# A change to a kernel

A Trainium2 kernel in raw Bass. Each change is traced through the code before it is run; then its result is given, and at the end why.

## The kernel

This version passes the check below. Parts that the changes do not touch are left out, as marked.

~~~python
from contextlib import ExitStack
import concourse.bass as bass
from concourse import mybir
def build_program(nc, x, ln_w, ln_b, q_w, q_dw, kv_w, kv_dw, proj_w, temperature, w1, w3, w5, wd, wf, out):
    f32, f16, i32 = mybir.dt.float32, mybir.dt.float16, mybir.dt.int32
    ALU = mybir.AluOpType
    ACT = mybir.ActivationFunctionType
    AX = mybir.AxisListType
    B, C, H, W = x.shape
    P = 128
    HEADS, GROUPS = 8, 32
    CG = C // GROUPS
    KV = kv_w.shape[0]
    KC = KV // 2
    HD = C // HEADS
    CO = C + KV
    QK = C + KC
    EPS = 1e-5
    BANK = 512
    AR = BANK // W
    AT = H // AR
    AD = 4
    NP = CO + C
    DC = 6
    DK = CO // DC
    DM = 3 * DC
    BW = 129
    GR = 8
    GS = H // GR
    VP = 32
    SR = 8
    SS = H // SR
    SI = SR + 4
    WP = W + 4
    TAPS = 25
    XP = 2
    XL = SR * W // BANK
    YSCALE = 64.0
    WTOP = 4096.0
    KIND_TAPS = (2, 3, 3)
    KIND_AT = (0, 2, 5)
    TERMS = (((1, None), (3, None)), ((0, None), (2, 1), (4, 3)), ((0, 1), (2, 3), (4, None)))
    FOLD = [t for kind in TERMS for t in kind]
    HR = SR // 2
    HC = W // 2
    ROWS = [HR + t - 1 for t in KIND_TAPS]
    COLS = [HC + t - 1 for t in KIND_TAPS]
    OUTS = HR * HC
    MEM = [(0, 0), (1, 0), (2, 0), (0, 1), (0, 2), (1, 1), (2, 1), (1, 2), (2, 2)]
    TIME = [(0, 0), (0, 1), (0, 2), (1, 0), (2, 0), (1, 1), (1, 2), (2, 1), (2, 2)]
    PSBANK = dict(zip(TIME, (0, 1, 2, 3, 4, 5, 6, 7, 2)))
    AT_EL, PART_END = {}, 0
# ... lines 53 to 55 left out
    WIDE = AT_EL[(0, 1)]
    PLAIN = AT_EL[(1, 1)]
    HALF = (PART_END + 1) // 2
    TWO_ROWS = [(0, True), (2, True), (4, False), (5, True), (7, False)]
    LOWS = {}
# ... lines 61 to 66 left out
                            for rt in range(KIND_AT[rk], KIND_AT[rk] + KIND_TAPS[rk])]
    NLOW = len(TWO_ROWS) + 16
    ctx = ExitStack()
    with ctx:
        def sb(name, shape, dt=f32):
            return ctx.enter_context(nc.sbuf_tensor(name, shape, dt))
        START = 4
        counted = []
        def sem(name):
            counted.append(ctx.enter_context(nc.semaphore(name)))
            return counted[-1]
        def plain_sem(name):
            return ctx.enter_context(nc.semaphore(name))
        X = sb("X", [C, (H + 2 * XP) * W])
        Q = sb("Q", [P, CO, H])
        work = sb("work", [P, 6592])
        W16 = sb("W16", [P, (2 * 64 + NLOW) * C], f16)
        taps16 = lambda k: W16[:, k * 64 * C:(k + 1) * 64 * C].rearrange("p (r x c) -> p r x c", r=8, x=8)
        wh = taps16(0)
        wl = taps16(1)
        wp = W16[:, 2 * 64 * C:].rearrange("p (n c) -> p n c", c=C)
        W32 = W16[0:C].bitcast(f32)
        FOLDED_AT = (2 * 64 + NLOW) * C // 2 - 5 * 5 * C
        folded = W32[:, FOLDED_AT:].rearrange("p (y n) -> p y n", y=5)
        proj = sb("proj", [C, NP])
        V = sb("V", [P, 3, 3 * CO])
        band = sb("band", [P, BW])
        ident = sb("ident", [P, P])
        center = sb("center", [C, C])
        gmean = sb("gmean", [C, C])
        pT = sb("pT", [C, C])
        cbias = sb("cbias", [P, CO])
        stats = sb("stats", [C, AT, 6])
        small = sb("small", [P, 64])
        edge = sb("edge", [C, 4, SS])
        emask = sb("emask", [C, 2, SS])
        vr = sb("vr", [P, AD, AR])
        sd = sb("sd", [P, AD, AR])
        rr = sb("rr", [P, AD, AR])
        epsc = sb("epsc", [P, 1])
        amask = sb("amask", [C, KC])
        tsums = sb("tsums", [C, 4, AT // 2])
        ps = ctx.enter_context(nc.psum_tensor("ps", [P, 8, BANK], f32))
        sq = work[:, 0:2 * AR * C].rearrange("p (i r c) -> p i r c", i=2, r=AR)
        pq = work[:, 768:768 + 2 * AR * CO].rearrange("p (i r c) -> p i r c", i=2, r=AR)
        y1 = work[0:C, 4000:4000 + AD * BANK].rearrange("p (i n) -> p i n", i=AD)
        att = work[:, 0:4 * P]
        mblk = work[:, 4 * P:4 * P + 4 * C].rearrange("p (j c) -> p j c", j=4)
        junk = [work[0:C, a:a + BANK] for a in (900, 900 + BANK)]
        T = work[:, 1940:1940 + 2 * DM * BW].rearrange("p (i m x) -> p i m x", i=2, m=DM)
        vT = work[:, 1940:1940 + AT * P]
        S = work[:, 0:2 * GR * QK].rearrange("p (i r c) -> p i r c", i=2, r=GR)
        vs = work[:, 6040:6040 + 2 * GR * VP].rearrange("p (i r c) -> p i r c", i=2, r=GR)
        Qf = Q[:, :, :].rearrange("p c h -> p (c h)")
        halfs = lambda k: Qf[:, k * HALF:(k + 1) * HALF].bitcast(f16)
        hi = [halfs(i) for i in range(2)]
        hi2 = [halfs(2 + i) for i in range(2)]
        lo = [halfs(4 + i) for i in range(2)]
        low = halfs(6)[0:C]
        y2 = Qf[0:C, 7 * HALF:7 * HALF + SI * WP].rearrange("p (r w) -> p r w", w=WP)
        rsum = Qf[0:C, 7 * HALF + SI * WP:7 * HALF + (SI + ROWS[0]) * WP].rearrange("p (r w) -> p r w", w=WP)
        assert 7 * HALF + (SI + ROWS[0]) * WP <= CO * H
        csum = work[0:C, 0:SI * COLS[0]].rearrange("p (r w) -> p r w", w=COLS[0])
        rcsum = work[0:C, SI * COLS[0]:(SI + ROWS[0]) * COLS[0]].rearrange("p (r w) -> p r w", w=COLS[0])
        ob = work[0:C, 1920:1920 + SR * W]
        mid = [work[0:C, 4000 + i * OUTS:4000 + (i + 1) * OUTS] for i in range(3)]
        part_view = lambda t, part: t[:, AT_EL[part]:AT_EL[part] + ROWS[part[0]] * COLS[part[1]]] \
            .rearrange("p (r w) -> p r w", w=COLS[part[1]])
        def both(t, ck):
            a = AT_EL[1, ck]
            return t[:, a:a + 2 * ROWS[1] * COLS[ck]].rearrange("p (s r w) -> p s r w", s=2, w=COLS[ck])
        def plain_views(t):
            grid = y2.rearrange("p (k s) (j c) -> p c s k j", s=2, c=2)
            return [(both(t[0:C], 1 + c), grid[:, c]) for c in range(2)]
        def sum_views(t):
            grid = rsum.rearrange("p k (j c) -> p c k j", c=2)
            return [(part_view(t[0:C], (0, 1 + c)), grid[:, c]) for c in range(2)] + \
                   [(both(t[0:C], 0), csum.rearrange("p (k s) j -> p s k j", s=2)), (part_view(t[0:C], (0, 0)), rcsum)]
        raw5 = Qf[0:C, 0:2400]
        raw3 = Qf[0:C, 2400:2400 + 864]
        rawd = Qf[0:C, 3264:3264 + 864]
        raw1 = Qf[0:C, 4128:4128 + 96]
        rawf = Qf[0:C, 4224:4224 + 384]
        wfT = Qf[0:C, 4608:4608 + 384].rearrange("p (b c) -> p b c", b=4)
        rawdw = Qf[:, 7392:7392 + 9 * CO].rearrange("p (m d) -> p m d", d=3)
        turned = Qf[:, 5000:5000 + 3 * CO]
        rdiff = work[0:C, 0:4 * 5 * C].rearrange("p (k x c) -> p k x c", k=4, x=5)
        fastrow = [W32[:, a:a + 8 * C].rearrange("p (x c) -> p x c", x=8) for a in (3 * 4 * C, 64 * C)]
        qw = Qf[0:C, 8700:8700 + 96]
        kvw = Qf[0:KV, 8796:8796 + 96]
        pw = Qf[0:C, 8892:8892 + 96]
        wT = Qf[0:C, 9000:9000 + CO]
        wTs = Qf[0:C, 9150:9150 + CO]
        lnbb = Qf[0:C, 9300:9300 + P]
        res = Qf[:, 9500:9500 + 3 * 43].rearrange("p (k i) -> p k i", k=3)
        onesr = Qf[0:1, 9700:9700 + P]
        def col(i, n=C):
            return small[0:n, i:i + 1]
        LNW, LNB, TEMP, MEAN, VAR, MG, DEV, VG, RSTD, SA, SBI, AMAX, POW, WSC, OSC, DIAG, RN, NMX, DEN, RDEN, RES0 = range(21)
        GMAX, FMAX = 25, 26
        def pair(name):
            return [sem(name + "0"), sem(name + "1")]
        s_w = plain_sem("weights_loaded")
        UG = 4
        s_first = [plain_sem("first_rows_loaded%d" % k) for k in range(SS // UG)]
        s_x = pair("rows_loaded")
        s_pool0 = plain_sem("constants_made")
        s_pt = plain_sem("setup_products")
        s_dv = plain_sem("setup_vector_steps")
        s_fold = plain_sem("setup_scalar_steps")
        s_fmax = plain_sem("largest_folded_weights")
        s_V = plain_sem("depthwise_taps_turned")
        s_split = plain_sem("weight_split_steps")
        s_st = sem("image_vector_steps")
        s_pst = sem("image_products")
        s_exp = sem("softmax_exponentials")
        s_y1 = sem("normed_tile")
        s_pa = sem("projected_tile")
        s_sq = sem("squared_tile")
        s_vr = sem("variance_sum")
        s_sd = sem("deviation_of_tile")
        s_rr = sem("rstd_of_tile")
        s_sqrt = sem("square_roots")
        s_pq = sem("scaled_tile")
        s_q = sem("stored_tile")
        s_T = sem("band_matrices")
        s_dw = sem("depthwise_chunk")
        s_qd = sem("stored_chunk")
        s_S = pair("gram_strip")
        s_vs = pair("value_strip")
        s_g = pair("gram_products")
        s_vt = pair("value_transposed")
        s_vc = pair("value_copied")
        s_o = sem("attention_tile")
        s_x1 = sem("x1_tile")
        s_bn = sem("tile_statistics")
        s_xs = sem("x1_tile_sums")
        s_y2 = sem("normed_rows")
        s_rs = sem("row_sums")
        s_sum = sem("all_sums")
        s_h = sem("high_parts")
        s_l = sem("low_parts")
        s_ext = pair("parts_placed")
        s_extlo = pair("low_parts_placed")
        EXT, EXTLO = 4 * 16, 5 * 16
        NPLACES = 24
        s_cv = sem("convolved_part")
        s_m0 = sem("shared_part_copied")
        s_mid = sem("partial_outputs")
        s_res = sem("residual_added")
        s_out = sem("output_written")
        SV = 10
        s_wt = plain_sem("weights_placed")
        NLOADS = 13
        N_RES, N_AMAX, N_GMAX, N_WSC = 7, 8, 10, 14
        N_COPIES = 4
        N_TURNED = 3 * (3 + 2)
        N_SPLIT = 4 + 8 * (8 + 2) + 1
        NPOOL = 22
        N_MEAN, N_VG, N_AFF = 1, 4, 7
        N_DIAG, N_SCALED, N_NMX, N_ATT, N_MBLK = (N_AFF + k for k in (4, 6, 9, 11, 15))
        N_TILES = N_MBLK + 5
        NST, NPST = N_TILES + N_AFF + 4, 6
        block = ctx.enter_context(nc.Block())
        class Steps:
            def __init__(self, s, base=0):
                self.s, self.base, self.n = s, base, 0
            def done(self, ins):
                ins.then_inc(self.s, 1)
                self.n += 1
            def value(self):
                return self.base + self.n
        @block.sync
        def _(sync):
            loads = [
                (qw, q_w), (kvw, kv_w), (pw, proj_w),
                (raw1, w1.rearrange("m c a b -> m (c a b)")),
                (raw3, w3.rearrange("m c a b -> m (c a b)")),
                (raw5, w5.rearrange("m c a b -> m (c a b)")),
                (rawd, wd.rearrange("m c a b -> m (c a b)")),
                (rawf, wf.rearrange("m c a b -> m (c a b)")),
                (col(LNW), ln_w.rearrange("(c o) -> c o", o=1)),
                (col(LNB), ln_b.rearrange("(c o) -> c o", o=1)),
                (col(TEMP), bass.AP(tensor=temperature.tensor, offset=0, ap=[[1, HEADS], [0, HD], [1, 1]])),
                (rawdw[:, 0:3 * C, :].rearrange("p m d -> p (m d)"),
                 bass.AP(tensor=q_dw.tensor, offset=0, ap=[[0, P], [1, 9 * C]])),
                (rawdw[:, 3 * C:3 * CO, :].rearrange("p m d -> p (m d)"),
                 bass.AP(tensor=kv_dw.tensor, offset=0, ap=[[0, P], [1, 9 * KV]])),
            ]
            for s_ in counted:
# ... lines 257 to 260 left out
            def load_rows(image, m, loaded):
                sync.dma_start(X[:, bass.ds(m * SR * W + XP * W, SR * W)] if not isinstance(m, int) else
                               X[:, (m * SR + XP) * W:((m + 1) * SR + XP) * W],
                               x[image, :, m * SR:(m + 1) * SR, :].rearrange("o c h w -> (o c) (h w)")).then_inc(loaded, 16)
# ... lines 265 to 268 left out
            for k, (rt, second) in enumerate(TWO_ROWS):
                for row in range(1 + second):
                    for ct in range(2):
                        q = 2 * row + ct
                        places.append((wp[32 * q:32 * q + 32, k, :], wh[64:C, rt + row, ct, :]))
            for ck in (1, 2):
                for q in range(3):
# ... lines 276 to 280 left out
            def place_low(b, m, i):
                for steps, start, end in ((2, PLAIN, PART_END), (6, 0, PLAIN)):
                    sync.wait_ge(s_h, (b * SS + m) * 6 + steps + START)
                    sync.dma_start(hi2[i][0:C, start:end], hi[i][0:C, start:end]).then_inc(s_ext[i], 16)
                sync.wait_ge(s_l, (b * SS + m) * 6 + 6 + START)
                copies = [(hi[i][C:P], 0, 0, 0, PART_END), (hi2[i][C:P], 32, 0, 0, PART_END),
                          (lo[i][0:32], 64, 0, 0, PART_END), (lo[i][32:64], 64, 1, 0, PART_END - 1),
                          (lo[i][64:96], 64, COLS[0], 0, WIDE), (lo[i][96:P], 64, COLS[0] + 1, 0, WIDE),
                          (lo[i][64:96], 64, 2, WIDE, PART_END - 2)]
                for k, (dst, channel, shift, start, end) in enumerate(copies):
                    sync.dma_start(dst[:, start:end], low[channel:channel + 32, start + shift:end + shift]) \
                        .then_inc(s_ext[i] if k < 2 else s_extlo[i], 16)
            with sync.Fori(0, B) as b:
                place_low(b, 0, 0)
                place_low(b, 1, 1)
                for m in range(SS):
                    i = m % 2
                    with sync.If(b < B - 1):
                        sync.wait_ge(s_res, b * SS + m + 1 + START)
                        sync.wait_ge(s_y2, (b * SS + min(m + 1, SS - 1) + 1) * 3 + START)
                        load_rows(bass.ds((b + 1) % B, 1), m, s_x[i])
                    sync.wait_ge(s_mid, (b * SS + m + 1) * SV + START)
                    sync.dma_start(out[bass.ds(b, 1), :, m * SR:(m + 1) * SR, :].rearrange("o c h w -> (o c) (h w)"),
                                   ob).then_inc(s_out, 16)
                    if m < SS - 2:
# ... lines 306 to 308 left out
        def _(pool):
            n = [0]
            def link(ins):
                n[0] += 1
                ins.then_inc(s_pool0, 1)
                pool.wait_ge(s_pool0, n[0])
# ... lines 315 to 336 left out
            link(pool.affine_select(out=m3[:, 0, :], in_=m3[:, 0, :], compare_op=ALU.is_ge, fill=-1e30, base=C // 2 - 1,
                                    pattern=[[0, KC // 2]], channel_multiplier=-1))
            link(pool.affine_select(out=m3[:, 1, :], in_=m3[:, 1, :], compare_op=ALU.is_ge, fill=-1e30, base=-(C // 2),
                                    pattern=[[0, KC // 2]], channel_multiplier=1))
            link(pool.memset(emask[:], 1.0))
            link(pool.memset(emask[:, 0, 0:1], 0.0))
# ... lines 343 to 362 left out
            def split_weights():
                split = Steps(s_split)
                def step(ins):
                    split.done(ins)
                    pool.wait_ge(s_split, split.value())
# ... lines 368 to 388 left out
                assert split.n == N_SPLIT
            with pool.Fori(0, B) as b:
                with pool.Fori(0, AT // 2) as t2:
                    for i in range(2):
                        pool.wait_ge(s_pq, b * AT + t2 * 2 + i + 1 + START)
                        pool.tensor_tensor(Q[:, :, bass.ds((t2 * 2 + i) * AR, AR)].rearrange("p c r -> p r c"), pq[:, i],
                                           cbias[:].unsqueeze(1).broadcast_to([P, AR, CO]), ALU.add).then_inc(s_q, 1)
                with pool.If(b < 1):
                    pool.wait_ge(s_q, AT + START)
                    split_weights()
                with pool.Fori(0, SS) as m:
                    pool.wait_ge(s_mid, (b * SS + m) * SV + 6 + START)
                    pool.tensor_tensor(ob, ob, X[:, bass.ds(m * SR * W + XP * W, SR * W)], ALU.add).then_inc(s_res, 1)
        @block.tensor
        def _(pe):
            setup = Steps(s_pt)
            mm, tr = nc.tensor.matmul, nc.tensor.transpose
            idc = ident[0:C, 0:C]
            pe.wait_ge(s_w, NLOADS * 16)
# ... lines 408 to 413 left out
            pe.wait_ge(s_dv, 4)
            setup.done(mm(ps[0:C, 2, 0:CO], center[:], wTs, start=True, stop=True))
            setup.done(mm(ps[:, 3, 0:CO], lnbb, wT, start=True, stop=True))
            k3, k5, kd = (a.rearrange("m (c t) -> m c t", c=C) for a in (raw3, raw5, rawd))
            for t in range(TAPS):
# ... lines 419 to 428 left out
                for m, (w, br) in enumerate(terms):
                    last = mm(ps[0:C, (4 + t // 5) % 8, t % 5 * C:(t % 5 + 1) * C], w, wfT[:, br, :],
                              start=m == 0, stop=m == len(terms) - 1)
                if t % 5 == 4:
                    setup.done(last)
            pe.wait_ge(s_dv, N_AMAX)
            setup.done(tr(ps[0:1, 1, 0:C], col(AMAX), idc))
            pe.wait_ge(s_dv, N_GMAX)
            pe.wait_ge(s_fold, N_COPIES)
            setup.done(mm(ps[0:C, 2, 0:1], onesr[0:1, 0:C], small[0:1, GMAX:GMAX + 1], start=True, stop=True))
            pe.wait_ge(s_fold, N_COPIES + 5)
            def keep_warm(bank, count):
                for _ in range(count):
                    mm(ps[:, bank, 0:P], ident[:], ident[:], start=True, stop=True)
            def group_means(st, first):
                pe.wait_ge(s_st, first + N_MEAN + START)
                st.done(mm(ps[0:C, 7, 0:1], gmean[:], col(MEAN), start=True, stop=True))
                keep_warm(0, 4)
                pe.wait_ge(s_st, first + N_VG + START)
                st.done(mm(ps[0:C, 7, 0:1], gmean[:], col(VG), start=True, stop=True))
            with pe.Fori(0, B) as b:
                st = Steps(s_pst, b * NPST)
                pe.wait_ge(s_m0, b * SS + START)
                keep_warm(0, 12)
                group_means(st, b * NST)
                keep_warm(0, 9)
                with pe.Fori(0, AT // AD) as t4:
                    for i in range(AD):
                        n = b * AT + t4 * AD + i
                        pe.wait_ge(s_y1, n + 1 + START)
                        pe.wait_ge(s_pq, n + 1 - AD + START)
                        for r in range(AR):
                            last = mm(ps[:, 2 * i + r // 2, r % 2 * 256:r % 2 * 256 + NP], y1[:, i, r * W:(r + 1) * W],
                                      proj[:], start=True, stop=True)
                        last.then_inc(s_pa, 1)
                pe.wait_ge(s_pq, b * AT + AT - AD + 1 + START)
                keep_warm(0, 27)
                with pe.Fori(0, DK // 2) as k2:
                    for i in range(2):
                        n = b * DK + k2 * 2 + i
                        pe.wait_ge(s_q, (b + 1) * AT + START)
                        pe.wait_ge(s_T, n + 1 + START)
                        pe.wait_ge(s_qd, n - 1 + START)
                        for c in range(DC):
                            o = ps[:, 4 + 2 * i + c // 3, c % 3 * H:(c % 3 + 1) * H]
                            src = Q[:, bass.ds((k2 * 2 + i) * DC + c, 1), :].rearrange("p o h -> p (o h)")
                            mm(o, T[:, i, 3 * c + 1, 0:W], src, start=True, stop=False)
                            mm(o[:, 1:H], T[:, i, 3 * c, 0:W], src[:, 0:H - 1], start=False, stop=False)
                            last = mm(o[:, 0:H - 1], T[:, i, 3 * c + 2, 0:W], src[:, 1:H], start=False, stop=True)
                        last.then_inc(s_dw, 1)
                def gram(g2, first):
                    for i in range(2):
                        n = b * (GS // 2) + g2
                        pe.wait_ge(s_S[i], n + 1 + START)
                        for r in range(GR):
                            last = mm(ps[0:QK, 0, 0:QK], S[:, i, r, :], S[:, i, r, :],
                                      start=first and i == 0 and r == 0, stop=True, skip_group_check=True)
                        last.then_inc(s_g[i], 1)
                        pe.wait_ge(s_vs[i], n + 1 + START)
                        pe.wait_ge(s_vc[i], n + START)
                        for j in range(GR // 4):
                            last = tr(ps[:, 1 + i, j * P:(j + 1) * P],
                                      vs[:, i, 4 * j:4 * j + 4, :].rearrange("p r c -> p (r c)"), ident[:])
                        last.then_inc(s_vt[i], 1)
                gram(0, True)
                with pe.Fori(1, GS // 2) as g2:
                    gram(g2, False)
                keep_warm(4, 7)
                pe.wait_ge(s_st, b * NST + N_SCALED + START)
                st.done(tr(ps[0:QK, 3, 0:QK], att[0:QK, P:P + QK], ident[0:QK, 0:QK]))
                keep_warm(4, 5)
                pe.wait_ge(s_st, b * NST + N_ATT + START)
                st.done(mm(ps[:, 3, 0:C], att[0:C, 3 * P:4 * P], pT[:], start=True, stop=True))
                keep_warm(4, 4)
                with pe.Fori(0, AT // AD) as t4:
                    for i in range(AD):
                        for j in range(2):
                            pe.wait_ge(s_vc[j], (b + 1) * (GS // 2) + START)
                        pe.wait_ge(s_st, b * NST + N_MBLK + START)
                        pe.wait_ge(s_x1, b * AT + t4 * AD + i + 1 - AD + START)
                        for j in range(AR):
                            last = mm(ps[0:C, 4 + i, j * W:(j + 1) * W], mblk[:, j, :],
                                      vT[:, bass.ds((t4 * AD + i) * P, P)], start=True, stop=True)
                        last.then_inc(s_o, 1)
                keep_warm(0, 22)
                group_means(st, b * NST + N_TILES)
                keep_warm(0, 64)
                assert st.n == NPST
                with pe.Fori(0, SS // 2) as m2:
                    for i in range(2):
                        m = b * SS + m2 * 2 + i
                        for q, part in enumerate(TIME):
                            rk, ck = part
                            h, h2, l = (part_view(t[i], part) for t in (hi, hi2, lo))
                            window = lambda t, r_, c_: t[:, r_:r_ + HR, c_:c_ + HC]
                            steps = []
                            for r_ in range(KIND_TAPS[rk]):
                                for c_ in range(KIND_TAPS[ck]):
                                    rt, ct = KIND_AT[rk] + r_, KIND_AT[ck] + c_
                                    steps.append((wh[:, rt, ct, :], window(h, r_, c_)))
                                    steps.append((wl[:, rt, ct, :], window(h2, r_, c_)))
                            for rt, ct, rows, k in LOWS[part]:
                                steps.append((wp[0:rows, k, :], window(l[0:rows], rt - KIND_AT[rk], ct - KIND_AT[ck])))
                            if q == 0:
                                pe.wait_ge(s_wt, NPLACES * 16)
                                pe.wait_ge(s_h, m * 6 + 6 + START)
                                pe.wait_ge(s_ext[i], (b * (SS // 2) + m2 + 1) * EXT + START)
                                pe.wait_ge(s_m0, m + START)
                            elif q == 1:
                                pe.wait_ge(s_mid, m * SV + START)
                            elif q == 8:
                                pe.wait_ge(s_mid, m * SV + 2 + START)
                            for k, (w, src) in enumerate(steps):
                                if q == 0 and k == len(steps) - len(LOWS[part]):
                                    pe.wait_ge(s_extlo[i], (b * (SS // 2) + m2 + 1) * EXTLO + START)
                                last = mm(ps[0:C, PSBANK[part], 0:OUTS], w, src, start=k == 0, stop=k == len(steps) - 1)
                            last.then_inc(s_cv, 1)
        @block.scalar
        def _(act):
# ... lines 548 to 558 left out
            def deviation(products):
                act.wait_ge(s_pst, products + START)
                act.activation(col(RSTD), ps[0:C, 7, 0:1], ACT.Sqrt, bias=epsc[0:C]).then_inc(s_sqrt, 1)
            with act.Fori(0, B) as b:
                deviation(b * NPST + 2)
                act.wait_ge(s_st, b * NST + N_AFF + START)
                def normed(t, i):
                    act.wait_ge(s_pa, b * AT + t + 1 - AD + START)
                    act.activation(y1[:, i, :], X[:, bass.ds(t * BANK + XP * W, BANK)], ACT.Identity,
                                   bias=col(SBI), scale=col(SA)).then_inc(s_y1, 1)
                def squares(t, i):
                    act.wait_ge(s_pa, b * AT + t + 1 + START)
                    act.wait_ge(s_vr, b * AT + t - 1 + START)
                    act.activation(sq[:, i % 2], ps[:, 2 * i:2 * i + 2, :].rearrange("p b (r c) -> p (b r) c", r=2)[:, :, CO:NP],
                                   ACT.Square, scale=float(C) ** -0.5).then_inc(s_sq, 1)
                def deviations(t, i):
                    act.wait_ge(s_vr, b * AT + t + 1 + START)
                    act.activation(sd[:, i, :], vr[:, i, :], ACT.Sqrt, bias=epsc[:]).then_inc(s_sd, 1)
                with act.Fori(0, 1) as t4:
                    for i in range(AD):
                        normed(t4 * AD + i, i)
                with act.Fori(0, AT // AD - 1) as t4:
                    for i in range(AD):
                        squares(t4 * AD + i, i)
                        normed(t4 * AD + AD + i, i)
                        deviations(t4 * AD + i, i)
                for i in range(AD):
                    squares(AT - AD + i, i)
                    deviations(AT - AD + i, i)
                with act.Fori(0, DK // 2) as k2:
                    for i in range(2):
                        act.wait_ge(s_dw, b * DK + k2 * 2 + i + 1 + START)
                        act.activation(Q[:, bass.ds((k2 * 2 + i) * DC, DC), :].rearrange("p (k c) h -> p k (c h)", k=2),
                                       ps[:, 4 + 2 * i:6 + 2 * i, 0:3 * H], ACT.Copy).then_inc(s_qd, 1)
                act.wait_ge(s_qd, (b + 1) * DK + START)
                with act.Fori(0, GS // 2) as g2:
                    n = b * (GS // 2) + g2
                    for i in range(2):
                        act.wait_ge(s_vt[i], n + START)
                        act.activation(vs[:, i, :, 0:KC], Q[:, QK:CO, bass.ds((g2 * 2 + i) * GR, GR)].rearrange("p c r -> p r c"),
                                       ACT.Copy).then_inc(s_vs[i], 1)
                    for i in range(2):
                        act.wait_ge(s_vt[i], n + 1 + START)
                        act.activation(vT[:, bass.ds((g2 * 2 + i) * 2 * P, 2 * P)], ps[:, 1 + i, 0:2 * P], ACT.Copy).then_inc(s_vc[i], 1)
                act.wait_ge(s_st, b * NST + N_DIAG + START)
                act.activation(col(DIAG, QK), col(DIAG, QK), ACT.Sqrt).then_inc(s_sqrt, 1)
                act.wait_ge(s_st, b * NST + N_NMX + START)
                act.activation(att[0:C, 2 * P + 32:2 * P + 32 + KC], att[0:C, 2 * P:2 * P + KC], ACT.Exp, bias=col(NMX),
                               accum_out=col(DEN)).then_inc(s_exp, 1)
                with act.Fori(0, AT // 2) as t2:
                    act.wait_ge(s_x1, b * AT + t2 * 2 + 1 + START)
                    xt = X[:, bass.ds(t2 * 2 * BANK + XP * W, BANK)]
                    act.wait_ge(s_xs, (b * (AT // 2) + t2) * 2 - 1 + START)
                    act.activation(junk[0], xt, ACT.Copy, scale=1.0 / BANK,
                                   accum_out=tsums[:, 0, bass.ds(t2, 1)]).then_inc(s_xs, 1)
                    act.wait_ge(s_xs, (b * (AT // 2) + t2) * 2 + START)
                    act.activation(junk[1], xt, ACT.Square, bias=col(MEAN), scale=-1.0,
                                   accum_out=tsums[:, 1, bass.ds(t2, 1)]).then_inc(s_xs, 1)
                deviation(b * NPST + 6)
                def prepare(m, i, gate):
# ... lines 619 to 622 left out
                    for lo_, hi_, bias, scale in ((2, SI - 2, col(SBI), col(SA)),
                                                  (0, 2, edge[:, 1, bass.ds(m, 1)], edge[:, 0, bass.ds(m, 1)]),
                                                  (SI - 2, SI, edge[:, 3, bass.ds(m, 1)], edge[:, 2, bass.ds(m, 1)])):
                        if lo_ == 0:
                            act.wait_ge(s_st, (b + 1) * NST + START)
                        act.activation(y2[:, lo_:hi_, 2:2 + W],
                                       X[:, bass.ds(m * SR * W + lo_ * W, (hi_ - lo_) * W)].rearrange("p (r w) -> p r w", w=W),
                                       ACT.Identity, bias=bias, scale=scale).then_inc(s_y2, 1)
                    act.wait_ge(s_y2, n * 3 + 3 + START)
# ... lines 632 to 638 left out
                def shared(m, q, dst):
                    act.wait_ge(s_cv, (b * SS + m) * 9 + q + 1 + START)
                    act.wait_ge(s_mid, (b * SS + m) * SV + START)
                    act.activation(dst, ps[0:C, PSBANK[TIME[q]], 0:OUTS], ACT.Copy, scale=col(OSC)).then_inc(s_m0, 1)
                prepare(0, 0, False)
                prepare(1, 1, False)
                with act.Fori(0, SS // 2 - 1) as m2:
                    for i in range(2):
                        shared(m2 * 2 + i, 0, mid[0])
                        prepare(m2 * 2 + 2 + i, i, True)
                for i in range(2):
                    shared(SS - 2 + i, 0, mid[0])
        @block.vector
        def _(dve):
            v = nc.vector
            setup = Steps(s_dv)
            def link(steps, ins):
                steps.done(ins)
                dve.wait_ge(steps.s, steps.value())
# ... lines 658 to 667 left out
            def statistics(m):
                for k in range(XL):
                    v.bn_stats(stats[:, bass.ds(m * XL + k, 1), :].rearrange("p o s -> p (o s)"),
                               X[:, bass.ds((m * XL + k) * BANK + XP * W, BANK)]).then_inc(s_bn, 1)
            def first_statistics(k):
                dve.wait_ge(s_first[k], UG * 16)
                with dve.Fori(k * UG, (k + 1) * UG) as m:
                    statistics(m)
            for k in range(SS // UG - 1):
                first_statistics(k)
            dve.wait_ge(s_pt, 14)
            for k in range(5):
                v.tensor_reduce(small[0:C, FMAX + k:FMAX + k + 1], ps[0:C, (4 + k) % 8, 0:5 * C], AX.X, ALU.max,
                                apply_absolute_value=True).then_inc(s_fmax, 1)
            dve.wait_ge(s_fmax, 5)
            link(setup, v.tensor_reduce(col(AMAX), small[0:C, FMAX:FMAX + 5], AX.X, ALU.max))
# ... lines 684 to 692 left out
            link(setup, v.tensor_scalar(col(WSC), col(WSC), WTOP, None, ALU.mult))
            assert setup.n == N_WSC
            link(setup, v.tensor_scalar(col(OSC), col(POW), 1.0 / (WTOP * YSCALE), None, ALU.mult))
            first_statistics(SS // UG - 1)
            def affine(st, pst, root, tiles, scale):
                dve.wait_ge(s_bn, tiles + START)
                v.memset(col(MG), 0.0)
                link(st, v.bn_aggr(small[0:C, MEAN:MEAN + 2], stats[:].rearrange("p t s -> p (t s)")))
                dve.wait_ge(s_pst, pst + 1 + START)
                link(st, v.tensor_copy(col(MG), ps[0:C, 7, 0:1]))
                link(st, v.tensor_tensor(col(DEV), col(MEAN), col(MG), ALU.subtract))
                link(st, v.scalar_tensor_tensor(col(VG), col(DEV), col(DEV), col(VAR), ALU.mult, ALU.add))
                dve.wait_ge(s_sqrt, root + START)
                link(st, v.reciprocal(col(RSTD), col(RSTD)))
                link(st, v.tensor_scalar(col(SA), col(RSTD), scale, None, ALU.mult))
                st.done(v.scalar_tensor_tensor(col(SBI), col(MG), -1.0, col(SA), ALU.mult, ALU.mult))
            with dve.Fori(0, B) as b:
                st = Steps(s_st, b * NST + START)
                affine(st, b * NPST, b * 3 + 1, b * 3 * AT // 2 + AT, 1.0)
                def variances(t, i):
                    dve.wait_ge(s_sq, b * AT + t + 1 + START)
                    v.tensor_reduce(vr[:, i, :], sq[:, i % 2], AX.X, ALU.add).then_inc(s_vr, 1)
                def scaled(t, i):
                    n = b * AT + t
                    dve.wait_ge(s_sd, n + 1 + START)
                    v.reciprocal(rr[:, i, :], sd[:, i, :]).then_inc(s_rr, 1)
                    dve.wait_ge(s_rr, n + 1 + START)
                    dve.wait_ge(s_q, n - 1 + START)
                    v.tensor_tensor(pq[:, i % 2], ps[:, 2 * i:2 * i + 2, :].rearrange("p b (r c) -> p (b r) c", r=2)[:, :, 0:CO],
                                    rr[:, i, :].unsqueeze(2).broadcast_to([P, AR, CO]), ALU.mult).then_inc(s_pq, 1)
                variances(0, 0)
                with dve.Fori(0, AT // AD - 1) as t4:
                    for i in range(AD):
                        variances(t4 * AD + i + 1, (i + 1) % AD)
                        scaled(t4 * AD + i, i)
                for i in range(AD):
                    if i < AD - 1:
                        variances(AT - AD + i + 1, i + 1)
                    scaled(AT - AD + i, i)
                with dve.Fori(0, DK // 2) as k2:
                    for i in range(2):
                        dve.wait_ge(s_dw, b * DK + k2 * 2 + i - 1 + START)
                        dve.wait_ge(s_out, b * SS * 16 + START)
                        dve.wait_ge(s_V, N_TURNED)
                        taps = V[:, :, bass.ds((k2 * 2 + i) * DM, DM)].rearrange("p j m -> p m j").unsqueeze(2)
                        mask = band[:].rearrange("p (i j) -> p i j", j=3).unsqueeze(1)
                        v.tensor_tensor(T[:, i].rearrange("p m (i j) -> p m i j", j=3),
                                        taps.broadcast_to([P, DM, BW // 3, 3]), mask.broadcast_to([P, DM, BW // 3, 3]),
                                        ALU.mult).then_inc(s_T, 1)
                dve.wait_ge(s_qd, (b + 1) * DK + START)
                dve.wait_ge(s_split, N_SPLIT)
                v.memset(vs[:, :, :, KC:VP], 0.0)
                with dve.Fori(0, GS // 2) as g2:
                    for i in range(2):
                        dve.wait_ge(s_g[i], b * (GS // 2) + g2 + START)
                        v.tensor_copy(S[:, i], Q[:, 0:QK, bass.ds((g2 * 2 + i) * GR, GR)].rearrange("p c r -> p r c")).then_inc(s_S[i], 1)
                dve.wait_ge(s_g[0], (b + 1) * (GS // 2) + START)
                v.memset(att[:, 3 * P:4 * P], 0.0)
                v.memset(mblk, 0.0)
                dve.wait_ge(s_g[1], (b + 1) * (GS // 2) + START)
                link(st, v.tensor_copy(att[0:QK, 0:QK], ps[0:QK, 0, 0:QK]))
                link(st, v.tensor_tensor(att[0:QK, P:P + QK], att[0:QK, 0:QK], ident[0:QK, 0:QK], ALU.mult))
                link(st, v.tensor_reduce(col(DIAG, QK), att[0:QK, P:P + QK], AX.X, ALU.add))
                link(st, v.tensor_scalar(col(DIAG, QK), col(DIAG, QK), 1e-24, None, ALU.max))
                dve.wait_ge(s_sqrt, b * 3 + 2 + START)
                link(st, v.reciprocal(col(RN, QK), col(DIAG, QK)))
                link(st, v.tensor_scalar(att[0:QK, P:P + QK], att[0:QK, 0:QK], col(RN, QK), None, ALU.mult))
                dve.wait_ge(s_pst, b * NPST + 3 + START)
                logits = att[0:C, 2 * P:2 * P + KC]
                link(st, v.tensor_scalar(logits, ps[0:C, 3, C:QK], col(RN), col(TEMP), ALU.mult, ALU.mult))
                link(st, v.tensor_tensor(logits, logits, amask[:], ALU.add))
                link(st, v.tensor_reduce(col(NMX), logits, AX.X, ALU.max, negate=True))
                dve.wait_ge(s_exp, b + 1 + START)
                link(st, v.reciprocal(col(RDEN), col(DEN)))
                link(st, v.tensor_scalar(att[0:C, 3 * P:4 * P].rearrange("p (j c) -> p j c", j=4)[:, :, 0:KC],
                                         att[0:C, 2 * P + 32:2 * P + 32 + KC].unsqueeze(1).broadcast_to([C, 4, KC]),
                                         col(RDEN), None, ALU.mult))
                dve.wait_ge(s_pst, b * NPST + 4 + START)
                for j in range(AR):
                    st.done(v.tensor_copy(mblk[VP * j:VP * (j + 1), j, :], ps[VP * j:VP * (j + 1), 3, 0:C]))
                with dve.Fori(0, AT // AD) as t4:
                    for i in range(AD):
                        t = t4 * AD + i
                        xt = X[:, bass.ds(t * BANK + XP * W, BANK)]
                        dve.wait_ge(s_o, b * AT + t + 1 + START)
                        v.tensor_tensor(xt, ps[0:C, 4 + i, :], xt, ALU.add).then_inc(s_x1, 1)
                        if i % 2 == 1:
                            dve.wait_ge(s_x1, b * AT + t + 1 + START)
                            v.bn_stats(stats[:, bass.ds(t, 1), :].rearrange("p o s -> p (o s)"), xt).then_inc(s_bn, 1)
                even = stats[:].rearrange("p (t s) (h f) -> p s f t h", s=2, h=2)[:, 0]
                twice = lambda a: a.unsqueeze(2).broadcast_to([C, AT // 2, 2])
                v.memset(y2[:, :, 0:2], 0.0)
                v.memset(y2[:, :, 2 + W:WP], 0.0)
                dve.wait_ge(s_xs, (b + 1) * AT + START)
                v.memset(col(MG), 0.0)
                link(st, v.tensor_copy(even[:, 1], twice(tsums[:, 0])))
                link(st, v.tensor_scalar(tsums[:, 2], tsums[:, 0], col(MEAN), None, ALU.subtract))
                link(st, v.scalar_tensor_tensor(tsums[:, 3], tsums[:, 2], -float(BANK), tsums[:, 2], ALU.mult, ALU.mult))
                link(st, v.tensor_tensor(tsums[:, 3], tsums[:, 3], tsums[:, 1], ALU.add))
                link(st, v.tensor_scalar(even[:, 2], twice(tsums[:, 3]), 0.5, None, ALU.mult))
                affine(st, b * NPST + 4, b * 3 + 3, (b + 1) * 3 * AT // 2, YSCALE)
                dve.wait_ge(s_st, st.value())
                for k in range(4):
                    st.done(v.tensor_scalar(edge[:, k, :], emask[:, k // 2, :], col(SA if k % 2 == 0 else SBI), None, ALU.mult))
                assert st.n == NST, st.n
                def sums(m):
                    n = b * SS + m
                    dve.wait_ge(s_y2, n * 3 + 3 + START)
                    dve.wait_ge(s_h, n * 6 + START)
                    v.tensor_tensor(rsum, y2[:, 1:SI - 1:2, :], y2[:, 2:SI:2, :], ALU.add).then_inc(s_rs, 1)
                    v.tensor_tensor(csum, y2[:, :, 1:WP - 1:2], y2[:, :, 2:WP:2], ALU.add).then_inc(s_sum, 1)
                    dve.wait_ge(s_rs, n + 1 + START)
                    v.tensor_tensor(rcsum, rsum[:, :, 1:WP - 1:2], rsum[:, :, 2:WP:2], ALU.add).then_inc(s_sum, 1)
                def lows(m, i, m2):
                    n = b * SS + m
                    dve.wait_ge(s_ext[1 - i], (b * (SS // 2) + m2) * EXT + START)
                    dve.wait_ge(s_extlo[1 - i], (b * (SS // 2) + m2) * EXTLO + START)
                    dve.wait_ge(s_sum, n * 2 + 2 + START)
                    views = zip(plain_views(low) + sum_views(low), plain_views(hi[i]) + sum_views(hi[i]))
                    for k, ((dst, src), (high, _)) in enumerate(views):
                        dve.wait_ge(s_h, n * 6 + k + 1 + START)
                        v.tensor_tensor(dst, src, high, ALU.subtract).then_inc(s_l, 1)
# ... lines 815 to 830 left out
                def final(m):
                    n = b * SS + m
                    quarter = ob.rearrange("p (k s j c) -> p s c k j", s=2, j=HC, c=2)
                    dve.wait_ge(s_res, n + 1 + START)
                    for s_ in range(2):
                        for c in range(2):
                            q = 5 + 2 * s_ + c
                            dve.wait_ge(s_cv, n * 9 + q + 1 + START)
                            v.scalar_tensor_tensor(quarter[:, s_, c], ps[0:C, PSBANK[TIME[q]], 0:OUTS].rearrange("p (k j) -> p k j", j=HC),
                                                   col(OSC), quarter[:, s_, c], ALU.mult, ALU.add).then_inc(s_mid, 1)
                def next_statistics(m, i, count):
                    with dve.If(b < B - 1):
                        dve.wait_ge(s_x[i], (b * (SS // 2) + count) * 16 + START)
                        statistics(m)
                def unit_pair(m2, first):
                    for i in range(2):
                        m = m2 * 2 + i
                        partial(m)
                        sums(m + 2)
                        if not (first and i == 0):
                            next_statistics(m - 1, 1 - i, m2 + i)
                        final(m)
                        lows(m + 2, i, m2 + 1 + i)
# ... lines 854 to 856 left out
                lows(1, 1, 1)
                unit_pair(0, True)
                with dve.Fori(1, SS // 2 - 1) as m2:
                    unit_pair(m2, False)
                for i in range(2):
                    m = SS - 2 + i
# ... lines 863 to 866 left out
_INS = ['x', 'L0_conv_ln_w', 'L0_conv_ln_b', 'L0_conv_q_w', 'L0_conv_q_dw', 'L0_conv_kv_w', 'L0_conv_kv_dw',
        'L0_conv_proj_w', 'L0_conv_temperature', 'L1_conv_w1', 'L1_conv_w3', 'L1_conv_w5', 'L1_conv_wd', 'L1_conv_wf']
def kernel(**inputs):
    import numpy as _np
    import concourse.bacc as _bacc
    from concourse import mybir as _mybir
    from concourse.bass_utils import run_bass_kernel_spmd as _run
    nc = _bacc.Bacc("TRN2", target_bir_lowering=False, num_devices=1)
    arrays, args = {}, []
    for name in _INS:
        a = _np.ascontiguousarray(inputs[name])
        arrays[f"in_{name}_dram"] = a
        args.append(nc.dram_tensor(f"in_{name}_dram", a.shape, _mybir.dt.from_np(a.dtype), kind="ExternalInput").ap())
    shape = inputs['x'].shape
    args.append(nc.dram_tensor("out_0_dram", shape, _mybir.dt.float32, kind="ExternalOutput").ap())
# ... lines 882 to 885 left out
~~~

## The check

Each version is built for the chip and then run in the instruction-level simulator with its race detector on. The run must end, and the outputs must be finite and agree with the reference within bounds. A version can fail by a data race, a semaphore race, a deadlock, NaN or inf, wrong values, a read of memory that it has not written, or a refusal by the build. The simulator fills memory that was never written with NaN and refuses most reads of bytes that still belong to an earlier tile. The race detector takes semaphore waits and drains, with what follows from them, as order. Queue order serves between TensorE's matmuls and transposes, except in the row-tile case below; on another engine it does not order a compute instruction's write after an earlier compute instruction's read, whatever the distance. It also counts as data races, when nothing orders them, two engines on one PSUM bank and 32-partition quadrant, reads included; two matmuls from different row tiles of one tiling mode into one bank and quadrant; and two Pool instructions in which different Q7 cores both read or both write the same 16 partitions, the cores being counted from each operand's start partition. A wait on an engine's compute instruction covers its earlier compute instructions. Most reads of SBUF or PSUM bytes last written under another tensor's name are refused, padding included.

## Change 1, to the kernel above

~~~diff
--- before.py
+++ after.py
@@ -115,7 +115,6 @@
         junk = [work[0:C, a:a + BANK] for a in (900, 900 + BANK)]
         T = work[:, 1940:1940 + 2 * DM * BW].rearrange("p (i m x) -> p i m x", i=2, m=DM)
         vT = work[:, 1940:1940 + AT * P]
-        S = work[:, 0:2 * GR * QK].rearrange("p (i r c) -> p i r c", i=2, r=GR)
         vs = work[:, 6040:6040 + 2 * GR * VP].rearrange("p (i r c) -> p i r c", i=2, r=GR)
         Qf = Q[:, :, :].rearrange("p c h -> p (c h)")
         halfs = lambda k: Qf[:, k * HALF:(k + 1) * HALF].bitcast(f16)
@@ -192,7 +191,6 @@
         s_T = sem("band_matrices")
         s_dw = sem("depthwise_chunk")
         s_qd = sem("stored_chunk")
-        s_S = pair("gram_strip")
         s_vs = pair("value_strip")
         s_g = pair("gram_products")
         s_vt = pair("value_transposed")
@@ -479,9 +477,9 @@
                 def gram(g2, first):
                     for i in range(2):
                         n = b * (GS // 2) + g2
-                        pe.wait_ge(s_S[i], n + 1 + START)
                         for r in range(GR):
-                            last = mm(ps[0:QK, 0, 0:QK], S[:, i, r, :], S[:, i, r, :],
+                            row = Q[:, 0:QK, (g2 * 2 + i) * GR + r]
+                            last = mm(ps[0:QK, 0, 0:QK], row, row,
                                       start=first and i == 0 and r == 0, stop=True, skip_group_check=True)
                         last.then_inc(s_g[i], 1)
                         pe.wait_ge(s_vs[i], n + 1 + START)
@@ -490,9 +488,9 @@
                             last = tr(ps[:, 1 + i, j * P:(j + 1) * P],
                                       vs[:, i, 4 * j:4 * j + 4, :].rearrange("p r c -> p (r c)"), ident[:])
                         last.then_inc(s_vt[i], 1)
-                gram(0, True)
-                with pe.Fori(1, GS // 2) as g2:
-                    gram(g2, False)
+                pe.wait_ge(s_qd, (b + 1) * DK + START)
+                for g2 in range(GS // 2):
+                    gram(g2, g2 == 0)
                 keep_warm(4, 7)
                 pe.wait_ge(s_st, b * NST + N_SCALED + START)
                 st.done(tr(ps[0:QK, 3, 0:QK], att[0:QK, P:P + QK], ident[0:QK, 0:QK]))
@@ -742,10 +740,6 @@
                 dve.wait_ge(s_qd, (b + 1) * DK + START)
                 dve.wait_ge(s_split, N_SPLIT)
                 v.memset(vs[:, :, :, KC:VP], 0.0)
-                with dve.Fori(0, GS // 2) as g2:
-                    for i in range(2):
-                        dve.wait_ge(s_g[i], b * (GS // 2) + g2 + START)
-                        v.tensor_copy(S[:, i], Q[:, 0:QK, bass.ds((g2 * 2 + i) * GR, GR)].rearrange("p c r -> p r c")).then_inc(s_S[i], 1)
                 dve.wait_ge(s_g[0], (b + 1) * (GS // 2) + START)
                 v.memset(att[:, 3 * P:4 * P], 0.0)
                 v.memset(mblk, 0.0)
~~~

### Trace

1. The diff, hunk by hunk.
- Hunk 1 removes the view `S` of `work[:, 0:2*GR*QK]`.
- Hunk 2 removes the semaphore pair `s_S` from `counted`.
- Hunk 3 drops TensorE's wait on `s_S[i]`; both gram operands become `row = Q[:, 0:QK, (g2*2+i)*GR + r]`, still into `ps[0:QK, 0, 0:QK]`.
- Hunk 4 adds `pe.wait_ge(s_qd, (b + 1) * DK + START)` and unrolls the `g2` loop in Python.
- Hunk 5 removes VectorE's copy loop into `S`, its waits on `s_g[i]` and its increments of `s_S[i]`.

2. Sizes. The input shapes are not printed. `raw1` holds 96 columns and `raw5` 2400 = 96 × 25, so C = 96. The band matrices `T[..., 0:W]` against 128 partitions and `AR = 4` blocks of `mblk` give W = 128. `vT` holds AT × 128 columns and is filled with GS × 256, which fits H = 128, AT = 32, GS = 16. KV is not printed; `r % 2 * 256 + NP` needs CO + 96 ≤ 256 and `KC ≤ VP = 32`, so QK = 96 + KC ≤ 128.

3. Is the new operand legal? `row` is SBUF, fp32, 128 partitions from dim 0, QK elements with step H = 128 elements, which is 512 bytes. The step is less than one row of `Q` (CO × H elements) and far below the 16-bit limit of 32768. The last index is (7×2+1)×8+7 = 127 < H. With `g2` from `range`, the index is a Python int, so the stationary operand has a static address. The Trainium skill, "TensorE: Matmul & The Clock Gate", gives a column step range only for fast weight load, which is off for fp32 in any case. The printed kernel already uses stepped channel views as matmul sources (`k3, k5, kd` rearranged "m (c t) -> m c t"), though their use is in lines left out. Output shape QK × QK matches as before: contraction over 128 partitions, 128 rows accumulated in order. The values equal those `S[:, i, r, :]` held, since `S` was `Q[:, 0:QK, rows]` rearranged "p c r -> p r c".

4. Who writes `Q` before TensorE reads it? ScalarE writes chunks of DC channels under the name `Q` with `.then_inc(s_qd, 1)`, DK per image. The new wait asks START + DK at b = 0 and START + 2·DK at b = 1, the same value ScalarE and VectorE wait for. Beyond the initial START, only ScalarE increments `s_qd`, and image b+1's increments need `s_dw` from TensorE after this point, so exactly the last chunk's increment meets the wait. All CO channels are written and ordered.

5. Who writes `Q` after the gram reads? `Qf` is reused for `hi`, `low`, `y2`, `rsum`. VectorE's `v.memset(y2[:, :, 0:2], 0.0)` and later writes follow `dve.wait_ge(s_g[0], ...)` and `dve.wait_ge(s_g[1], (b + 1) * (GS // 2) + START)`; `s_g[1]` reaches START + 8(b+1) on the very last gram matmul. ScalarE's `prepare` follows `act.wait_ge(s_st, b * NST + N_DIAG + START)`, whose increments come after VectorE's `s_g[1]` wait. The DMAs of `place_low` wait on `s_h` and `s_l`, later still. Pool's next write of `Q` waits `s_pq` of image b+1, far down the chain. `split_weights` is partly left out; VectorE's wait on `s_split` stays in place.

6. PSUM bank 0. The gram writes it after the `keep_warm(0, 27)` of the same queue; VectorE's read of tile 28 in banks 0–1 is covered by `pe.wait_ge(s_pq, b * AT + AT - AD + 1 + START)`, and all tiles by the `s_q` wait. `start=first and i == 0 and r == 0` is true once, at g2 = 0. The transposes go to banks 1 and 2, not bank 0. Closed.

7. The waits that left with the removed block. VectorE's waits on `s_g[i]` guarded the reuse of `S` only. But the wait on `s_S[i]` also gave TensorE an order behind VectorE. VectorE ran, in its queue: `dve.wait_ge(s_qd, ...)`, `dve.wait_ge(s_split, N_SPLIT)`, `v.memset(vs[:, :, :, KC:VP], 0.0)`, then the copy with `.then_inc(s_S[i], 1)`. A wait on an engine's compute instruction covers its earlier compute instructions, so `pe.wait_ge(s_S[0], n + 1 + START)` covered the memset. The memset itself increments nothing.

8. Does TensorE read the memset bytes? Yes: `tr(ps[:, 1 + i, j*P:(j+1)*P], vs[:, i, 4*j:4*j+4, :] ...)` reads all VP = 32 columns of 4 rows, 128 elements, columns KC:VP included. The region is non-empty when KC < 32; the memset in the passing code and `att[..., 0:KC]` inside blocks of 32 indicate padding exists.

9. Does another wait order the memset before the transpose? TensorE's waits ahead of the first transpose at b = 0, g2 = 0, i = 0:
- `s_qd` ≥ START + DK: ScalarE, following `s_dw`, following `s_T`; VectorE's last `s_T` increment comes before the memset.
- `s_vs[0]` ≥ START + 1: ScalarE's copy into `vs[:, i, :, 0:KC]`, after `s_qd` and `s_vt[0]` ≥ START, met at once. No VectorE semaphore.
- `s_vc[0]` ≥ START, met at once.
For later trips (g2 = 3, g2 = 7) the waits stay between ScalarE and TensorE. VectorE's next increment after the memset is `link(st, v.tensor_copy(att...))`, after `s_g[1]` is complete; TensorE first waits on it with `N_SCALED`, after all transposes. Nothing orders the VectorE write of `vs[..., KC:VP]` against the TensorE reads, on any image.

10. What the bytes hold meanwhile. `vs` is `work[6040:6552]`; `T` spans 1940 to 1940 + 2×18×129 = 6584, so the padding holds band-matrix values, written under `work`. No unwritten read arises. On timing, at b = 0 VectorE also waits for `s_split` from Pool while TensorE no longer does; if the split is late the transposes read first and the memset lands afterwards, unordered. Otherwise the memset lands first and the read is unordered. Either way the pair is a conflict without a semaphore. Stale finite padding would meet zero rows of `mblk` (from `v.memset(att[:, 3 * P:4 * P], 0.0)`), so values alone would probably stay right.

11. The split order. TensorE formerly followed `split_weights` through `s_S`. What the split touches is left out; its printed views are `rdiff` in `work[0:C, 0:1920]` and `W16`, which the gram does not touch, and `att`/`mblk` writes still follow VectorE's `s_split` wait. ScalarE's `vT` starts at 1940, above 1920, although it too loses its order behind the split.

12. Deadlock and counts. `s_g`, `s_vt`, `s_vs`, `s_vc` each get 8 increments per image as before; no wait on `s_S` remains. The `att` memsets follow `s_g[0]` complete and previously guarded `S`; harmless now. The initialising loop over `counted` is left out.

13. Weighing. A refusal of the stepped stationary operand would come first but no printed rule supports it. Counts close, values agree. The certain fault on every schedule is the unordered pair of step 9: VectorE's memset of `vs[:, :, :, KC:VP]` against TensorE's transpose of `vs`. The forecast is a data race reported in the first image's gram phase.

Verdict before the run: it fails with a data race (chance of passing: 7 in 100).

### Result

The version failed with a data race.

~~~text
RaceCondition: Single-core race (core 0)
READ(work) without proper synchronization with prior op WRITE(work) which is DVE instruction #181, but this READ is only synchronized with DVE instructions through #180.
Prior Instruction I-3715 : DVE Memset wait:S[weight_split_steps]>=85 out=[dt.float32@work_set+6064:[[6592, 128], [32, 16], [1, 8]]] mode=Const constant=0 
Current Instruction I-1827 :  PE Matmult wait:S[value_copied0]>=R[PE_tmp_1824] out=[dt.float32@ps_set+512:[[4096, 128], [1, 128]]] in=[dt.float32@ident_set:[[128, 128], [1, 128]], dt.float32@work_set+6040:[[6592, 128], [1, 128]]] start_tensor_calc=True stop_tensor_calc=True is_transpose=True tile_size=(128, 128) tile_position=(0, 0) 
~~~

## Trying a fix

Steps 7 to 9 found this fault. Write I-3715, DVE #181, is the `vs` padding memset; read I-1827 is the first transpose, holding the `value_copied0` wait. Its order reaches only #180. The memset must signal TensorE; one counted increment per image, awaited before the gram, supplies that.

~~~diff
--- before.py
+++ after.py
@@ -192,4 +192,5 @@
         s_dw = sem("depthwise_chunk")
         s_qd = sem("stored_chunk")
+        s_pad = sem("value_padding_cleared")
         s_vs = pair("value_strip")
         s_g = pair("gram_products")
@@ -490,4 +491,5 @@
                         last.then_inc(s_vt[i], 1)
                 pe.wait_ge(s_qd, (b + 1) * DK + START)
+                pe.wait_ge(s_pad, b + 1 + START)
                 for g2 in range(GS // 2):
                     gram(g2, g2 == 0)
@@ -740,5 +742,5 @@
                 dve.wait_ge(s_qd, (b + 1) * DK + START)
                 dve.wait_ge(s_split, N_SPLIT)
-                v.memset(vs[:, :, :, KC:VP], 0.0)
+                v.memset(vs[:, :, :, KC:VP], 0.0).then_inc(s_pad, 1)
                 dve.wait_ge(s_g[0], (b + 1) * (GS // 2) + START)
                 v.memset(att[:, 3 * P:4 * P], 0.0)
~~~

The memset increments `s_pad` once per image, and TensorE awaits START + b + 1 before any transpose. The next increment follows VectorE's `s_g[1]` wait, so the count cannot run ahead. TensorE is also behind `s_split` again. No cycle arises, since VectorE needs nothing from the gram before the memset. Likely the left-out loop starts `s_pad` at START like every counted semaphore. A hidden second race or a refusal of the strided operand remains the smaller risk. Chance of passing: 89 in 100.

The patched version passed the check.

The pass confirms that `s_pad` orders the padding memset before the transposes; the patched version was not run on a chip. The fault is cured, and the direct gram operands stay. The wait also holds the first gram matmuls, which read no `vs`, behind the memset and `s_split`; it could stand before the first transpose instead. That the left-out loop starts `s_pad` at START was a guess, flagged as likely.

## Why change 1 failed

The deciding rule is the check's: a wait on an engine's compute instruction covers its earlier compute instructions. In the original kernel `pe.wait_ge(s_S[i], n + 1 + START)` protected the pair, because the copy into `S` followed the memset in VectorE's queue.

On a chip the pair would be unordered too: the Trainium skill, "Trainium Architecture — The Big Picture", says that engines synchronize only through semaphores. By the code the output would likely stay right (not run), since uncleared padding holds finite `T` values that meet zero rows of `mblk`.

The trace in hindsight. Steps 7 to 9 hold and decided the case. The message settles what step 8 had to infer because KV is not printed: the padding is 8 columns wide, so KC = 24. The build accepted the stepped stationary operand `row`, which step 3 had supported partly by left-out lines. Step 11 rested on the left-out `split_weights`; the order behind `s_split` whose loss it noted is back in the patched version, where the memset that increments `s_pad` follows that wait.

To carry over. When a staging copy and its semaphore are removed, list the earlier instructions on the producing engine that the removed wait also covered, such as a padding memset that increments nothing, and check whether the consumer reads bytes that they write, or writes bytes that they read or write, with no other wait that covers them.
